# A change to a kernel

A Trainium2 kernel in raw Bass for eight cores. Each change is traced through the code before it is run; then its result is given, and at the end why.

## The inputs

From the reference program:

~~~python
kernel_name = 'mk_seq_postln_d1_jaxref_1024_0634b2'
def setup_inputs(seed: int = 0):
    np.random.seed(seed)
    _w = jnp.asarray
    def _L0_attn_setup():
        import jax, jax.numpy as jnp
        import numpy as np
        B, S, E, H, D = (2, 2048, 1024, 16, 64)
        key = jax.random.key(seed)
        ks = jax.random.split(key, 9)
        sc = 0.02
        return {'x': jax.random.normal(ks[0], (B, S, E), dtype=jnp.float32), 'Wq': jax.random.normal(ks[1], (H, E, D), dtype=jnp.float32) * sc, 'bq': jax.random.normal(ks[2], (H, D), dtype=jnp.float32) * sc, 'Wk': jax.random.normal(ks[3], (H, E, D), dtype=jnp.float32) * sc, 'bk': jax.random.normal(ks[4], (H, D), dtype=jnp.float32) * sc, 'Wv': jax.random.normal(ks[5], (H, E, D), dtype=jnp.float32) * sc, 'bv': jax.random.normal(ks[6], (H, D), dtype=jnp.float32) * sc, 'Wo': jax.random.normal(ks[7], (E, E), dtype=jnp.float32) * sc, 'bo': jax.random.normal(ks[8], (E,), dtype=jnp.float32) * sc}
    _L0_attn_in = _L0_attn_setup()
    def _L0_ffn_setup():
        import jax, jax.numpy as jnp
        import numpy as np
        DIM = 1024
        HIDDEN = 3072
        SCALE = 1.0 / 127.0
        def _dequant(w_int, dtype):
            return w_int.astype(dtype) * jnp.asarray(SCALE, dtype)
        key = jax.random.key(seed)
        k_x, k_g, k_u, k_d = jax.random.split(key, 4)
        x = jax.random.normal(k_x, (4, 2048, DIM), dtype=jnp.float32)
        w_gate = jax.random.randint(k_g, (HIDDEN, DIM), -127, 128, dtype=jnp.int32)
        w_up = jax.random.randint(k_u, (HIDDEN, DIM), -127, 128, dtype=jnp.int32)
        w_down = jax.random.randint(k_d, (DIM, HIDDEN), -127, 128, dtype=jnp.int32)
        return {'x': x, 'w_gate': w_gate, 'w_up': w_up, 'w_down': w_down}
    _L0_ffn_in = _L0_ffn_setup()
    _d = {
        "L0_attn_x": _L0_attn_in["x"],
        "L0_attn_Wq": _L0_attn_in["Wq"],
        "L0_attn_bq": _L0_attn_in["bq"],
        "L0_attn_Wk": _L0_attn_in["Wk"],
        "L0_attn_bk": _L0_attn_in["bk"],
        "L0_attn_Wv": _L0_attn_in["Wv"],
        "L0_attn_bv": _L0_attn_in["bv"],
        "L0_attn_Wo": _L0_attn_in["Wo"],
        "L0_attn_bo": _L0_attn_in["bo"],
        "L0_ffn_w_gate": _L0_ffn_in["w_gate"],
        "L0_ffn_w_up": _L0_ffn_in["w_up"],
        "L0_ffn_w_down": _L0_ffn_in["w_down"],
    }
    _x0 = _d["L0_attn_x"]
    _d["L0_attn_x"] = jax.random.normal(jax.random.fold_in(jax.random.key(seed), 1), (4, 4096, 1024), dtype=_x0.dtype)
    del _x0
    return _d
~~~

## The kernel

This version passes the check below. Parts that the changes do not touch are left out, as marked.

~~~python
import itertools
import numpy as np
import ml_dtypes
from contextlib import ExitStack
import concourse.bass as bass
import concourse.mybir as mybir
from concourse.bass_utils import run_bass_kernel_spmd
F32 = mybir.dt.float32
BF16 = mybir.dt.bfloat16
I32 = mybir.dt.int32
AF = mybir.ActivationFunctionType
ALU = mybir.AluOpType
SEQ, EMB, NHEAD, DHEAD, HID = 4096, 1024, 16, 64, 3072
NPAIR, NEC, NHC = 8, 8, 24
NTC = SEQ // 128
NQ = 2176
SCALE = 0.125
FS2 = 1.0 / (127.0 * 127.0)
EPS = 1e-5
NSLOT = 11
STEP = 2
LAG = 16
PROJECTED = 7
NROWS = 7
NOUT = 4
SBUF0 = 16512
KB = 1024
class Role:
    def __init__(self, rows, sets, parts, ny2):
        self.rows = rows
        self.n = sum(b - a for a, b in rows)
        self.keys = max(b for _, b in rows)
        self.chunks = self.keys // 128
        self.xblocks = [(k, min(512, self.keys - k)) for k in range(0, self.keys, 512)]
        self.blocks = []
        self.spans = []
        q0 = 0
        for a, b in rows:
            self.blocks += [(q0 + r - a, min(256, b - r), r // 128) for r in range(a, b, 256)]
            for a1, b1 in ((a, min(b, 1024)), (max(a, 1024), b)):
                self.spans += [(q0 + r - a, min(512, b1 - r)) for r in range(a1, b1, 512)]
            q0 += b - a
        self.sets = sets
        self.nset = sum(sets)
        self.parts = parts
        self.ny2 = ny2
    def key(self, q):
        for a, b in self.rows:
            if q < b - a:
                return a + q
            q -= b - a
ROLES = (Role(((768, 2944),), (9, 8), (384, 512), 3),
         Role(((0, 768), (2944, 4096)), (8, 7), (512, 448), 4))
class Plan:
    SCORES, PRODUCTS, CHANGE, EXP, MASK, EVICT, DIVIDE, STATS, NORM = 1, 0.28, 0.5, 4.72, 1.5, 3.5, 3.2, 3.6, 4
    LINK = 1.2
    def __init__(self, role):
        self.role = role
        self.quarters = []
        self.block_end = []
        for p in range(NPAIR):
            for b, (_, n, k0) in enumerate(role.blocks):
                for kc in range(k0 + n // 128):
                    for qt in range(max(kc - k0, 0), n // 128):
                        self.quarters.append((p, b, kc, qt))
                self.block_end.append(len(self.quarters) - 1)
        n = len(self.quarters)
        self.tiles = [range(h, min(h + 4, n)) for h in range(0, n, 4)]
        ends = sorted({t[-1] for t in self.tiles} | set(self.block_end))
        self.pv_count = {h: i + 1 for i, h in enumerate(ends)}
        self.steps = -(-len(self.tiles) // STEP)
        self.masked = {}
        self.for_scores = {}
        self.for_products = {}
        self.need = {}
        for h, (p, b, kc, qt) in enumerate(self.quarters):
            if self.diagonal(h):
                self.masked.setdefault(h // 4, len(self.masked))
            span = b if p == 0 else max(j for j, (q0, _) in enumerate(role.spans) if q0 <= role.blocks[b][0])
            for u in (('K', p, kc // 4), ('Q', p, span)):
                if u not in self.need:
                    self.for_scores.setdefault(h, []).append(u)
                    self.need[u] = h // (4 * STEP)
            u = ('V', p // 2, kc // 2)
            if u not in self.need:
                self.for_products.setdefault(h, []).append(u)
                self.need[u] = h // (4 * STEP) + 1
        self.units = []
        self.unit_no = {}
        self.first_of = set()
        self.bank = []
        self.before = []
# ... lines 93 to 97 left out
        self.pass_end = []
        q0 = 0
        for half, part in enumerate(role.parts):
            q1 = q0 + 128 * role.sets[half]
            parts = range(q0, q1, part)
            early = range(4) if half == 0 else range(0)
            for q in parts:
                self.waves += [(half * NHC + i, q, part) for i in early]
            for i in range(len(early), NHC):
                self.waves += [(half * NHC + i, q, part) for q in parts]
            self.pass_end.append(len(self.waves) - 1)
            q0 = q1
        first = self._first_units()
        for i, u in enumerate(first):
            self._unit(*u, bank=i % 3)
        self.nfirst = len(first)
        self._attention()
        self._network()
    def size(self, u):
        if u[0] == 'K':
            return self.role.xblocks[u[2]][1] // 64
        if u[0] == 'Q':
            return self.q_rows(u)[1] // 64
        if u[0] == 'V':
            return 4 * len(self.v_chunks(u))
        return dict(W=8, Y=24, T=2)[u[0]]
    def q_rows(self, u):
        return self.role.blocks[u[2]][:2] if u[1] == 0 else self.role.spans[u[2]]
    def v_chunks(self, u):
        return range(2 * u[2], min(2 * u[2] + 2, self.role.chunks))
    def diagonal(self, h):
        _, b, kc, qt = self.quarters[h]
        return kc == self.role.blocks[b][2] + qt
    def _first_units(self):
        if self.role is ROLES[0]:
            return [('K', 0, 0), ('V', 0, 0), ('V', 0, 1), ('K', 1, 0), ('K', 0, 1), ('Q', 0, 0), ('V', 0, 2),
                    ('V', 0, 3)]
        out = []
        for i in range(7):
            out += [('K', 0, i), ('V', 0, 2 * i), ('V', 0, 2 * i + 1)]
            if i == 0:
                out += [('K', 1, 0), ('Q', 0, 0), ('Q', 0, 1)]
            else:
                out += [('K', 1, i)]
            if i == 1:
                out += [('Q', 0, 2)]
        return out + [('Q', 0, 3)]
    def _attention(self):
        n, nb = len(self.tiles), len(self.role.blocks)
        shares = self._shares()
        norms = {}
# ... lines 149 to 154 left out
        def on_dve(when, long, what):
            nonlocal dve
            for x in sorted(x for x in later if x[0] <= when):
                later.remove(x)
                dve = max(dve, x[0]) + x[1]
                self.dve.append(x[2])
                if x[2][0] == 'M':
                    mask_end[x[2][1]] = dve + self.LINK
            if what:
                dve = max(dve, when) + long
                self.dve.append(what)
            return dve + self.LINK
        def seen(h):
            m = h // 4
            if not self.diagonal(h):
                return exp_end[m] + self.LINK
            if m not in mask_end:
                when, long, _ = next(x for x in later if x[2] == ('M', m))
                return max(dve, when) + long + self.LINK
            return mask_end[m]
        for g in range(self.steps):
            here = range(STEP * g, min(STEP * g + STEP, n))
            begin = max(clock, exp_end.get(STEP * g - 3, 0))
            for m in here:
                clock = max(clock, exp_end.get(m - 3, 0)) + self.SCORES
                act = exp_end[m] = max(act, clock) + self.EXP
                self.pe.append(('S', m))
                self.act.append(('X', m))
                if m in self.masked:
                    later.append((act + self.LINK, self.MASK * sum(self.diagonal(h) for h in self.tiles[m]),
                                  ('M', m)))
            for qt in norms.get(g - 1, ()):
                self.act.append(('R', qt))
                later.append((act + 4, self.NORM, ('N', qt)))
            clock += self.CHANGE
            for m in range(max(STEP * g - STEP, 0), STEP * g):
                ready += self.tiles[m]
            queue = list(shares.get(g, ()))
            while queue or ready and (clock < begin + STEP * self.EXP or len(ready) > LAG):
                on_dve(clock, 0, None)
                may_u = queue and (queue[0][1] > 0 or clock >= bank_free)
                p_time = 0
                if ready:
                    p_time = seen(ready[0])
                    if self._first(ready[0]):
                        p_time = max(p_time, o_free)
                may_p = ready and clock >= p_time
                border = any(self._first(h) for h in ready[1:])
                if not may_u and not may_p:
                    if not queue and self._first(ready[0]) and g < self.steps - 1:
                        break
                    clock = min(([bank_free] if queue else []) + ([p_time] if ready else []))
                elif may_u and not (may_p and border):
                    u, first, last = queue.pop(0)
                    if first == 0:
                        self._new(*u)
                        done = self.quarters[ready[0]] if ready else self.quarters[4 * STEP * g]
                        assert u[0] != 'V' or done[0] >= 2 * u[1] - 2, u
                        assert u[0] != 'W' or ('P', self.block_end[nb * 7 + u[1] // 2]) in self.pe, u
                    no = self.unit_no[u]
                    self.pe.append(('U', (no, first, last)))
                    clock += last - first
                    if last == self.size(u):
                        bank_free = on_dve(clock + self.LINK, self.EVICT, ('E', no))
                        if u[0] == 'W':
                            later.append((dve + 0.1, self.STATS, ('A', no)))
                        if u[0] == 'W' and u[2] == 1:
                            norms.setdefault(g, []).append(u[1])
                else:
                    h = ready.pop(0)
                    block = self._products(h)
                    clock += self.PRODUCTS
                    if block is not None:
                        o_free = on_dve(clock + self.LINK, self.DIVIDE, ('D', block))
            clock += self.CHANGE
        self.late_p = ready + [h for m in here for h in self.tiles[m]]
        on_dve(max([x[0] for x in later], default=0), 0, None)
        done = {what for what in self.dve if what[0] == 'N'}
        self.late = [qt for g in sorted(norms) for qt in norms[g] if ('N', qt) not in done]
    def _first(self, h):
        return self.quarters[h][2:] == (0, 0)
    def _products(self, h):
        self.pe.append(('P', h))
        if h not in self.block_end:
            return None
        return self.block_end.index(h)
    def _shares(self):
        out = {}
        nb = len(self.role.blocks)
        def last_step(p):
            return self.block_end[nb * p + nb - 1] // (4 * STEP)
        units = []
        for u, need in self.need.items():
            if u in self.unit_no:
                continue
            kind, a, i = u
            first = 0
            if kind in 'KQ' and a >= 2:
                first = last_step(a - 2)
            elif kind == 'V' and a >= 2:
                first = last_step(2 * a - 3) + 5
            units.append((first, need, u))
        begin = last_step(NPAIR - 2) + PROJECTED
        units = [(first, min(need, begin), u) for first, need, u in units]
        self._spread(out, sorted(units, key=lambda x: x[1]), range(begin))
        rows = []
        for qt in range(NROWS):
            first = self.block_end[nb * (NPAIR - 1) + qt // 2] // (4 * STEP) + 6
            rows += [(first, self.steps, ('W', qt, 0)), (first, self.steps, ('W', qt, 1))]
            if qt:
                rows.append((first, self.steps, ('T', qt - 1)))
        self._spread(out, rows, range(begin, self.steps))
        return out
    def _spread(self, out, units, steps):
        units = list(units)
        flow = [self.size(u) for _, _, u in units]
        left = 0
        needs = [need for _, need, _ in units]
        now, done = None, 0
        for g in steps:
            here = out[g] = []
            total, rate = 0, 0.0
            for need, size in zip(needs, flow):
                total += size
                rate = max(rate, total / max(need - g, 1))
            left += rate
            for k, size in enumerate(flow):
                part = min(size, rate)
                flow[k] -= part
                rate -= part
            while now or units:
                must = (now or units[0])[1] <= g + 1
                if not now:
                    may = [x for x in units if x[0] <= g]
                    if not may or left < 2 and not must:
                        break
                    now = may[0]
                    units.remove(now)
                size = self.size(now[2])
                share = size - done if must or left >= size - done - 2.5 or size < 8 else 4
                here.append((now[2], done, done + share))
                done += share
                left -= share
                if done < size:
                    break
                assert g < now[1], (g, now)
                now, done = None, 0
                if left < 8 and not (units and units[0][1] <= g + 1):
                    break
        assert not units and not now
    def _waves(self, *ws):
        for w in ws:
            self.pe.append(('G', w))
            self.act.append(('G', w))
            self.dve.append(('H', w))
    def _network(self):
        role = self.role
        ring = itertools.cycle((4, 3, 0))
        def unit(*u):
            self._unit(*u, bank=next(ring))
# ... lines 315 to 321 left out
        for qt in self.late:
# ... lines 323 to 325 left out
        w = 0
        for qt in range(NROWS, role.nset):
            if qt > NROWS:
                unit('W', qt, 0)
# ... lines 330 to 334 left out
            w += 1
        unit('T', role.nset - 2)
        self.dve.append(('N', role.nset - 1))
        self._waves(w, w + 1, w + 2)
        unit('T', role.nset - 1)
        w += 3
        q0 = 0
        for half in range(2):
            self._waves(*range(w, self.pass_end[half] + 1))
            w = self.pass_end[half] + 1
            for qt in range(q0, q0 + role.sets[half]):
                unit('Y', qt, 0)
                if qt > q0:
                    self.dve.append(('N', role.nset + qt - 1))
                unit('Y', qt, 1)
                self.act.append(('R', role.nset + qt))
            if half == 0:
                self._waves(w)
                w += 1
            self.dve.append(('N', role.nset + qt))
            q0 += role.sets[half]
    def _new(self, *unit, bank=0):
        no = self.unit_no[unit] = len(self.units)
        if unit[:2] not in {u[:2] for u in self.units}:
            self.first_of.add(unit)
        self.units.append(unit)
        self.bank.append(bank)
        self.before.append(self.last_in[bank])
        self.last_in[bank] = no
        return no
    def _unit(self, *unit, bank=0):
        u = self._new(*unit, bank=bank)
        self.pe.append(('U', (u, 0, self.size(unit))))
        self.dve.append(('E', u))
        if unit[0] in 'WY':
            self.dve.append(('A', u))
    def done(self, *unit):
        return self.unit_no[unit] + 1
    def all_done(self, kind, a):
        return max(no for no, u in enumerate(self.units) if u[:2] == (kind, a)) + 1
def build():
    nc = bass.Bass("TRN2", target_bir_lowering=False)
    es = ExitStack()
    d = {}
    for name, shape, dt in [
        ('x', (8, 128, NEC, 512), F32), ('xq', (NQ, EMB), F32),
        ('wq', (NPAIR, 128, NEC, 128), F32), ('wk', (NPAIR, 128, NEC, 128), F32),
        ('wv', (4, 128, NEC, 256), F32), ('wo', (128, NPAIR, EMB), F32),
        ('bq', (128, NPAIR), F32), ('bk', (128, NPAIR), F32),
        ('bo', (128, EMB), F32), ('bv', (128, 4, 256), F32),
        ('wg', (NHC, 128, NEC, 128), I32), ('wu', (NHC, 128, NEC, 128), I32),
        ('wd', (128, NHC, EMB), I32),
        ('mk', (128, 128), BF16), ('ident', (128, 128), BF16), ('role', (1, 1), I32),
    ]:
        d[name] = nc.dram_tensor(name, list(shape), dt, kind="ExternalInput").ap()
    y = nc.dram_tensor('y', [NQ, EMB], F32, kind="ExternalOutput").ap()
    es.enter_context(nc.sbuf_tensor('arena', [128, 207 * KB], mybir.dt.uint8))
    ps_s = [es.enter_context(nc.psum_tensor(f'ps_s{i}', [128, 2, 512], F32)) for i in range(3)]
    ps_u = es.enter_context(nc.psum_tensor('ps_u', [128, 512], F32))
    bank_o = es.enter_context(nc.psum_tensor('bank_o', [128, 512], F32))
    ps_o = bank_o[:, 0:260].rearrange("p (q h f) -> p q h f", q=2, h=2)
    unit_banks = [ps_u[:], ps_s[2][:, 0, :], ps_s[2][:, 1, :], ps_s[0][:, 0, :], ps_s[0][:, 1, :]]
    def sem(name):
        return es.enter_context(nc.semaphore(name))
# ... lines 399 to 432 left out
    def place(name, kb, shape, dt):
        return nc.alloc_sbuf_tensor_at(name, list(shape), dt, offset=SBUF0 + int(kb * KB))
    wgb = place('wgb', 80, [128, 4, NEC, 128], BF16)
    wub = place('wub', 88, [128, 4, NEC, 128], BF16)
    V2 = place('V2', 96, [128, 2, NTC, 4, 65], BF16)
    wo_sb = place('wo_sb', 96, [128, NPAIR, EMB], BF16)
    x01 = place('x01', 80, [128, NEC, 1024], BF16)
    wq_sb = place('wq_sb', 152.5, [128, 2, NEC, 128], BF16)
    wk_sb = place('wk_sb', 156.5, [128, 2, NEC, 128], BF16)
    wv_sb = place('wv_sb', 160.5, [128, 2, NEC, 256], BF16)
    xq_sb = [place(f'xq_sb{i}', kb, [128, EMB], F32)
             for i, kb in enumerate((160.5, 164.5, 191.5, 195.5, 199.5, 64, 68, 72, 76, 52, 56, 60))]
    PT = place('PT', 168.5, [128, NSLOT, 2, 512], BF16)
    o_nat = place('o_nat', 203.5, [128, NOUT, 2, 128], BF16)
    gs = place('gs', 203.5, [128, 2, 512], BF16)
    ident = place('ident_sb', 206, [128, 128], BF16)
    mask_sb = place('mask_sb', 206.25, [128, 128], BF16)
    bv_sb = place('bv_sb', 199.5, [128, 4, 256], F32)
    rec = place('rec', 206.5, [128, 2, 2, 2], F32)
    bq_sb = place('bq_sb', 206.6875, [128, NPAIR], F32)
    bk_sb = place('bk_sb', 206.71875, [128, NPAIR], F32)
    eps_sb = place('eps_sb', 206.75, [128, 1], F32)
    st = place('st', 206.78125, [128, 2, 2, 6], F32)
    mv = place('mv', 206.875, [128, 2, 2], F32)
    ln_sb = place('ln_sb', 206.90625, [128, 2, 1], F32)
    rs = place('rs', 206.9375, [128, 2, 1], F32)
    consts = [('bq', bq_sb), ('bk', bk_sb), ('mk', mask_sb), ('ident', ident)]
    def programs(r):
        role = ROLES[r]
        plan = Plan(role)
        nq, ny2, nblock = role.n, role.ny2, len(role.blocks)
        ntile = len(plan.tiles)
        rows_pass = 128 * max(role.sets)
        def place(name, kb, shape, dt):
            return nc.alloc_sbuf_tensor_at(f'{name}_{r}', list(shape), dt, offset=SBUF0 + int(kb * KB))
        o_allT = place('o_allT', 0, [128, NPAIR, nq], BF16)
        x1T = place('x1T', 0, [128, NEC, nq], BF16)
        x2 = place('x2', (34, 32)[r], [128, NEC, role.keys - 1024], BF16)
        x1 = place('x1', (34, 32)[r], [128, role.nset, EMB], BF16)
        y2 = place('y2', (68, 64)[r], [128, ny2, EMB], F32)
        y1 = place('y1', (124, 129)[r], [128, 2, (1280, EMB)[r]], F32)[:, :, 0:EMB]
        hT = place('hT', 96, [128, NHC, rows_pass], BF16)
        K2T = place('K2T', 129, [128, 2, role.keys], BF16)
        Q2T = place('Q2T', (140.5, 145)[r], [128, 2, nq], BF16)
        wd_sb = place('wd_sb', (150, 144)[r], [128, NHC, EMB], BF16)
        def xT(ec, k, n):
            return x01[:, ec, k:k + n] if k + n <= 1024 else x2[:, ec, k - 1024:k + n - 1024]
        def hslot(hc):
            return (hc + 8) % NHC
        def pass_row(q):
            return q if q < 128 * role.sets[0] else q - 128 * role.sets[0]
        def xq_slot(qt):
            return qt if qt < 12 else qt - 8
        def block_rows(b):
            return b // nblock, *role.blocks[b % nblock][:2]
        def ot_count(b):
            return 16 * (b // NOUT + 1)
        def sync_program(sp):
            for b in range(NPAIR * nblock):
                sp.wait_ge(sem_o, b + 1)
                p, q, n = block_rows(b)
                sp.dma_start(o_allT[:, p, q:q + n].rearrange("p (q k) -> p q k", k=128),
                             o_nat[:, b % NOUT, 0:n // 128].rearrange("p q f -> p (q f)"),
                             transpose=True).then_inc(sem_ot[b % NOUT], 16)
            last = role.nset - 1
            for j in range(last):
                sp.wait_ge(sem_n, role.nset + j + 1)
                sp.dma_start(y[j * 128:(j + 1) * 128], y2[:, j % ny2]).then_inc(sem_y[j % ny2], 16)
            sp.wait_ge(sem_n, role.nset + last + 1)
            sp.dma_start(y[last * 128:(last + 1) * 128, 0:512], y2[:, last % ny2, 0:512]).then_inc(sem_last[0], 16)
            for i in range(ny2):
                sp.wait_ge(sem_y[i], 16 * len(range(i, last, ny2)))
        def gpsimd_program(pool):
            def load_qk(p):
                if p >= 2:
                    pool.wait_ge(sem_unit, plan.all_done('K', p - 2))
                    pool.wait_ge(sem_unit, plan.all_done('Q', p - 2))
                pool.dma_start(wk_sb[:, p % 2], d['wk'][p]).then_inc(sem_wk[p % 2], 16)
                pool.dma_start(wq_sb[:, p % 2], d['wq'][p]).then_inc(sem_wq[p % 2], 16)
            def load_v(g):
                if g >= 2:
                    pool.wait_ge(sem_unit, plan.all_done('V', g - 2))
                pool.dma_start(wv_sb[:, g % 2], d['wv'][g]).then_inc(sem_wv[g % 2], 16)
            def load_x(b):
                k, n = role.xblocks[b]
                pool.dma_start(x2[:, :, k - 1024:k + n - 1024], d['x'][b][:, :, 0:n]).then_inc(sem_xin[b], 16)
            def load_bo(qt):
                pool.dma_start(xq_sb[xq_slot(qt)][:], d['bo']).then_inc(sem_bo[xq_slot(qt)], 16)
            def add_rows(qt):
                slot = xq_slot(qt)
                pool.wait_ge(sem_bo[slot], 16 * (qt // 12 + 1))
                pool.dma_start(xq_sb[slot][:], d['xq'][qt * 128:(qt + 1) * 128],
                               accum_op=ALU.add).then_inc(sem_xq[slot], 16)
            def load_gu(i):
                if i >= 4:
                    pool.wait_ge(sem_u, max(w for w, x in enumerate(plan.waves) if x[0] == i - 4) + 1)
                hc = i % NHC
                pool.dma_start(wgb[:, i % 4], d['wg'][hc]).then_inc(sem_wgu[i % 4], 16)
                pool.dma_start(wub[:, i % 4], d['wu'][hc]).then_inc(sem_wgu[i % 4], 16)
# ... lines 532 to 534 left out
            for a in range(2):
                pool.memset(V2[:, a, :, :, 64:65], 1.0).then_inc(sem_preset, 1)
            for b in range(3, len(role.xblocks)):
                load_x(b)
            if r == 0:
# ... lines 540 to 545 left out
            load_v(3)
            for p in range(4, NPAIR):
                load_qk(p)
            pool.wait_ge(sem_pv, plan.pv_count[plan.block_end[nblock * 6 - 1]])
            pool.dma_start(wo_sb[:], d['wo']).then_inc(sem_wo, 16)
            pool.wait_ge(sem_ev, plan.all_done('V', 3))
# ... lines 552 to 561 left out
            for qt in range(5, 12):
                add_rows(qt)
            for qt in range(12, role.nset):
                pool.wait_ge(sem_ev, plan.done('W', xq_slot(qt), 1))
                load_bo(qt)
                add_rows(qt)
            def load_wd(c):
                pool.dma_start(wd_sb[:, 4 * c:4 * c + 4], d['wd'][:, 4 * c:4 * c + 4]).then_inc(sem_wd, 16)
            pool.wait_ge(sem_pv, len(plan.pv_count))
            for c in range(3):
                load_wd(c)
            load_gu(4)
            for c in range(3, 6):
                load_wd(c)
                load_gu(2 + c)
            for i in range(8, 2 * NHC):
                load_gu(i)
        def tensor_program(pe):
            def busy(n):
                for _ in range(n):
                    pe.matmul(ps_s[0][:, 0, :], PT[:, 0, 0, 0:128], PT[:, 0, 0, :], start=True, stop=True)
            seen_exp = seen_ev = seen_o = seen_ot = 0
            def project(unit, ps, first, last):
                kind, a, i = unit
                size = plan.size(unit)
                if kind == 'K':
                    if first == 0:
                        if unit in plan.first_of:
                            pe.wait_ge(sem_wk[a % 2], 16 * (a // 2 + 1))
# ... lines 591 to 594 left out
                    k, n = role.xblocks[i]
                    for ec in range(NEC * first // size, NEC * last // size):
                        if a == 0 and i == 0 and ec % 2 == 0:
                            if ec:
                                busy(5)
                            pe.wait_ge(sem_x0[ec // 2], 16)
                        inst = pe.matmul(ps[:, 0:n], wk_sb[:, a % 2, ec, :], xT(ec, k, n),
                                         start=(ec == 0), stop=(ec == NEC - 1))
                elif kind == 'Q':
                    q0, n = plan.q_rows(unit)
                    k = role.key(q0)
                    if first == 0:
                        if unit in plan.first_of:
                            pe.wait_ge(sem_wq[a % 2], 16 * (a // 2 + 1))
                        if a == 0 and k + n > 512:
                            pe.wait_ge(sem_xin[(k + n - 1) // 512], 16)
                    for ec in range(NEC * first // size, NEC * last // size):
                        inst = pe.matmul(ps[:, 0:n], wq_sb[:, a % 2, ec, :], xT(ec, k, n),
                                         start=(ec == 0), stop=(ec == NEC - 1))
                else:
                    if first == 0 and unit in plan.first_of:
                        if a == 0:
                            busy(8)
                        pe.wait_ge(sem_wv[a % 2], 16 * (a // 2 + 1))
                    for j in range(2 * first, 2 * last):
                        h, ec = j // NEC, j % NEC
                        c = 2 * i + h
                        inst = pe.matmul(ps[:, h * 256:(h + 1) * 256],
                                         xT(ec, c * 128, 128),
                                         wv_sb[:, a % 2, ec, :],
                                         start=(ec == 0), stop=(ec == NEC - 1))
                return inst
            def rows_out(unit, ps, first, last):
                nonlocal seen_ot
                _, qt, half = unit
                if unit == ('W', 0, 0):
                    pe.wait_ge(sem_wo, 16)
                b = nblock * 7 + qt // 2
                if b >= seen_ot:
                    seen_ot = b + 1
                    if qt == 0:
                        for i in range(b - NOUT + 1, b):
                            pe.wait_ge(sem_ot[i % NOUT], ot_count(i))
                    pe.wait_ge(sem_ot[b % NOUT], ot_count(b))
                for hdc in range(first, last):
                    inst = pe.matmul(ps, o_allT[:, hdc, qt * 128:(qt + 1) * 128],
                                     wo_sb[:, hdc, half * 512:(half + 1) * 512],
                                     start=(hdc == 0), stop=(hdc == NPAIR - 1))
                return inst
            def transposed(qt, ps):
                pe.wait_ge(sem_n, qt + 1)
                out = ps.bitcast(BF16).rearrange("p (e k) -> p e k", k=128)
                for ec in range(NEC):
                    inst = pe.transpose(out[:, ec, :], x1[:, qt, ec * 128:(ec + 1) * 128], ident[:])
                return inst
            def down(unit, ps):
                _, qt, half = unit
                if qt == 0 and half == 0:
                    pe.wait_ge(sem_wd, 16 * 6)
                if half == 0:
                    last = max(w for w, (i, q, n) in enumerate(plan.waves)
                               if q <= 128 * qt + 127 < q + n and i % NHC == NHC - 1)
                    pe.wait_ge(sem_h, last + 1)
                q = pass_row(128 * qt)
                for hc in range(NHC):
                    inst = pe.matmul(ps, hT[:, hslot(hc), q:q + 128],
                                     wd_sb[:, hc, half * 512:(half + 1) * 512],
                                     start=(hc == 0), stop=(hc == NHC - 1))
                return inst
            def scores(m):
                nonlocal seen_exp, seen_ev
                if m - 2 > seen_exp:
                    seen_exp = m - 2
                    pe.wait_ge(sem_exp, m - 2)
# ... lines 669 to 672 left out
                while h <= plan.tiles[m][-1]:
                    p, b, kc, qt = plan.quarters[h]
                    n = 2 if h < plan.tiles[m][-1] and plan.quarters[h + 1][:3] == (p, b, kc) else 1
                    for k in range(n):
                        for u in plan.for_scores.get(h + k, ()):
                            if plan.done(*u) > seen_ev:
                                seen_ev = plan.done(*u)
                                pe.wait_ge(sem_ev, plan.done(*u))
                    c, q = 128 * (h % 4), role.blocks[b][0] + 128 * qt
                    for i in range(2):
                        rows = slice(64 * i, 64 * i + 64)
                        inst = pe.matmul(ps_s[m % 3][:, i, c:c + 128 * n],
                                         K2T[rows, p % 2, kc * 128:(kc + 1) * 128],
                                         Q2T[rows, p % 2, q:q + 128 * n],
                                         start=True, stop=True, tile_position=(64 * i, 0))
                    h += n
                inst.then_inc(sem_s, 1)
            def products(h):
# ... lines 691 to 693 left out
                if h == 0:
                    pe.wait_ge(sem_preset, 3)
                if kc == 0 and qt == 0 and nblock * p + b > seen_o:
                    seen_o = nblock * p + b
                    pe.wait_ge(sem_o, nblock * p + b)
                for u in plan.for_products.get(h, ()):
                    if plan.done(*u) > seen_ev:
                        seen_ev = plan.done(*u)
                        pe.wait_ge(sem_ev, plan.done(*u))
                if plan.diagonal(h):
                    if not any(plan.diagonal(k) for k in range(4 * m, h)):
                        seen_exp = max(seen_exp, m + 1)
                        pe.wait_ge(sem_mask, plan.masked[m] + 1)
                elif m + 1 > seen_exp:
# ... lines 708 to 717 left out
            def wave(w):
                nonlocal seen_ev
                i, q, n = plan.waves[w]
                hc = i % NHC
                if w == 0:
                    pe.wait_ge(sem_exp, ntile)
                if w == min(k for k, x in enumerate(plan.waves) if x[0] == i):
                    pe.wait_ge(sem_wgu[i % 4], 32 * (i // 4 + 1))
                if hc == 0 and plan.done('T', (q + n - 1) // 128) > seen_ev:
# ... lines 727 to 740 left out
            for what, no in plan.pe:
                if what == 'U':
                    no, first, last = no
                    unit, ps = plan.units[no], unit_banks[plan.bank[no]]
                    if first == 0 and plan.before[no] is not None and plan.before[no] + 1 > seen_ev:
                        seen_ev = plan.before[no] + 1
                        pe.wait_ge(sem_ev, seen_ev)
                    if first == 0 and plan.bank[no] >= 3 and (ntile - 1) // 3 * 3 + 1 > seen_exp:
                        seen_exp = (ntile - 1) // 3 * 3 + 1
                        pe.wait_ge(sem_exp, seen_exp)
                    if unit[0] == 'W':
                        inst = rows_out(unit, ps, first, last)
                    elif unit[0] == 'T':
                        inst = transposed(unit[1], ps)
                    elif unit[0] == 'Y':
                        inst = down(unit, ps)
                    else:
                        inst = project(unit, ps, first, last)
                    if last == plan.size(unit):
                        inst.then_inc(sem_unit, 1)
                elif what == 'S':
                    scores(no)
                elif what == 'P':
                    products(no)
                else:
                    wave(no)
        def scalar_program(act):
            act.wait_ge(sem_preset, 3)
            for what, no in plan.act:
# ... lines 770 to 775 left out
                elif what == 'R':
# ... lines 777 to 780 left out
                    act.activation(rs[:, no % 2], ln_sb[:, no % 2], AF.Exp,
                                   scale=-0.5).then_inc(sem_rs, 1)
                else:
                    if no < 2:
                        for b in range(NPAIR * nblock - NOUT, NPAIR * nblock):
                            if b % NOUT // 2 == no:
                                act.wait_ge(sem_ot[b % NOUT], ot_count(b))
# ... lines 788 to 791 left out
                    act.activation(gs[:, no % 2, 0:n], ps_s[1 + no % 2][:, 0, 0:n], AF.Silu,
                                   scale=1.0 / 127.0).then_inc(sem_silu, 1)
            last = role.nset - 1
            act.wait_ge(sem_n, 2 * role.nset + 1)
            act.dma_start(y[last * 128:(last + 1) * 128, 512:EMB], y2[:, last % ny2, 512:EMB]).then_inc(sem_last[1], 16)
        def vector_program(dve):
            def project(unit, ps):
# ... lines 799 to 803 left out
                elif kind == 'Q':
                    q, n = plan.q_rows(unit)
                    dve.tensor_scalar(Q2T[:, a % 2, q:q + n], ps[:, 0:n],
                                      bq_sb[:, a:a + 1], None, ALU.add).then_inc(sem_ev, 1)
                else:
                    c = plan.v_chunks(unit)
                    if a < 2 and unit in plan.first_of:
                        dve.wait_ge(sem_bv[a], 16)
                    dve.tensor_add(V2[:, a % 2, c[0]:c[-1] + 1, :, 0:64],
                                   ps[:, 0:256 * len(c)].rearrange("p (c h f) -> p c h f", h=4, f=64),
                                   bv_sb[:, a].rearrange("p (h f) -> p h f", f=64).unsqueeze(1)
                                   .broadcast_to([128, len(c), 4, 64])).then_inc(sem_ev, 1)
            def normalised(b):
                dve.wait_ge(sem_pv, plan.pv_count[plan.block_end[b]])
                n = block_rows(b)[2] // 128
                dve.reciprocal(rec[:, b % 2, 0:n], ps_o[:, 0:n, :, 64]).then_inc(sem_rec, 1)
                if b >= NOUT:
                    dve.wait_ge(sem_ot[b % NOUT], ot_count(b - NOUT))
                dve.wait_ge(sem_rec, b + 1)
                dve.tensor_mul(o_nat[:, b % NOUT, 0:n].rearrange("p q (h f) -> p q h f", f=64),
                               ps_o[:, 0:n, :, 0:64],
                               rec[:, b % 2, 0:n].unsqueeze(3).broadcast_to([128, n, 2, 64])).then_inc(sem_o, 1)
            def statistics(row, half, norm):
                dve.bn_stats(st[:, norm % 2, half, :], row).then_inc(sem_bn, 1)
                if half == 1:
                    dve.wait_ge(sem_bn, 2 * norm + 2)
                    dve.bn_aggr(mv[:, norm % 2, :], st[:, norm % 2]).then_inc(sem_mv, 1)
            def rows_out(unit, ps, no):
                _, qt, half = unit
                cols = slice(half * 512, (half + 1) * 512)
                if half == 0:
                    dve.wait_ge(sem_xq[xq_slot(qt)], 16 * (qt // 12 + 1))
                    if qt >= 2:
                        dve.wait_ge(sem_n, qt - 1)
                dve.tensor_add(y1[:, qt % 2, cols], ps, xq_sb[xq_slot(qt)][:, cols]).then_inc(sem_ev, 1)
            def down(unit, ps, no):
                _, qt, half = unit
                cols = slice(half * 512, (half + 1) * 512)
                if half == 0 and qt >= ny2:
                    dve.wait_ge(sem_y[qt % ny2], 16 * (qt // ny2))
                dve.scalar_tensor_tensor(y2[:, qt % ny2, cols], ps, FS2, x1[:, qt, cols],
                                         ALU.mult, ALU.add).then_inc(sem_ev, 1)
            dve.wait_ge(sem_const, 16 * len(consts))
            for what, no in plan.dve:
                if what == 'E':
# ... lines 849 to 857 left out
                    elif unit[0] == 'Y':
                        down(unit, ps, no)
                    else:
                        project(unit, ps)
                elif what == 'A':
# ... lines 863 to 865 left out
                    if kind == 'W':
                        statistics(y1[:, qt % 2, cols], half, qt)
                    else:
                        statistics(y2[:, qt % ny2, cols], half, role.nset + qt)
                elif what == 'M':
                    dve.wait_ge(sem_exp, no + 1)
# ... lines 872 to 879 left out
                elif what == 'N':
                    dve.wait_ge(sem_rs, no + 1)
                    if no < role.nset:
                        src, dst = y1[:, no % 2], x1[:, no]
                    else:
                        src = dst = y2[:, (no - role.nset) % ny2]
                    for cols in ((slice(0, EMB),) if no < 2 * role.nset - 1 else (slice(0, 512), slice(512, EMB))):
                        dve.tensor_scalar(dst[:, cols], src[:, cols], mv[:, no % 2, 0:1], rs[:, no % 2],
                                          ALU.subtract, ALU.mult).then_inc(sem_n, 1)
                else:
                    i, q, n = plan.waves[no]
                    dve.wait_ge(sem_u, no + 1)
# ... lines 892 to 894 left out
                    q = pass_row(q)
                    dve.tensor_mul(hT[:, hslot(i % NHC), q:q + n], ps_s[1 + no % 2][:, 1, 0:n],
                                   gs[:, no % 2, 0:n]).then_inc(sem_h, 1)
        return sync_program, gpsimd_program, tensor_program, scalar_program, vector_program
# ... lines 899 to 901 left out
        def _(sp):
            for name, dst in consts:
                sp.dma_start(dst[:], d[name]).then_inc(sem_const, 16)
            sp.dma_start(bv_sb[:, 0], d['bv'][:, 0]).then_inc(sem_bv[0], 16)
            role = sp.alloc_register('role_sp')
            sp.reg_load(role, d['role'][0:1, 0:1])
            with sp.If_eq(role, 1):
                roles[1][0](sp)
            with sp.Else():
                roles[0][0](sp)
            for i in range(2):
                sp.wait_ge(sem_last[i], 16)
# ... lines 914 to 931 left out
        def _(pe):
            role = pe.alloc_register('role_pe')
            pe.reg_load(role, d['role'][0:1, 0:1])
            pe.wait_ge(sem_zero, 1)
            for _ in range(24):
                pe.matmul(ps_s[0][:, 0, :], PT[:, 0, 0, 0:128], PT[:, 0, 0, :], start=True, stop=True)
            with pe.If_eq(role, 1):
                roles[1][2](pe)
            with pe.Else():
                roles[0][2](pe)
        @block.scalar
        def _(act):
            role = act.alloc_register('role_act')
            act.reg_load(role, d['role'][0:1, 0:1])
            with act.If_eq(role, 1):
                roles[1][3](act)
            with act.Else():
                roles[0][3](act)
        @block.vector
        def _(dve):
            role = dve.alloc_register('role_dve')
            dve.reg_load(role, d['role'][0:1, 0:1])
            dve.memset(PT[:, 0, 0, :], 0.0).then_inc(sem_zero, 1)
            with dve.If_eq(role, 1):
                roles[1][4](dve)
            with dve.Else():
                roles[0][4](dve)
    es.close()
    return nc
def _prep_shared(inp):
# ... lines 962 to 973 left out
    def qk_tiles(W):
        fm = np.ascontiguousarray(np.transpose(W, (1, 0, 2)).reshape(EMB, EMB))
        out = np.empty((NPAIR, 128, NEC, 128), np.float32)
        for p in range(NPAIR):
            blk = fm[:, 128 * p:128 * (p + 1)]
            out[p] = blk.reshape(NEC, 128, 128).transpose(1, 0, 2)
        return np.ascontiguousarray(out)
# ... lines 981 to 1000 left out
def own_rows(r):
    return np.concatenate([np.arange(a, b) for a, b in ROLES[r].rows])
# ... lines 1003 to 1025 left out
~~~

## The check

Each version is built for the chip and then run in the instruction-level simulator with its race detector on. The run must end, and the outputs must be finite and agree with the reference within bounds. A version can fail by a data race, a semaphore race, a deadlock, NaN or inf, wrong values, a read of memory that it has not written, or a refusal by the build. The simulator fills memory that was never written with NaN and refuses most reads of bytes that still belong to an earlier tile.

## Change 1, to the kernel above

~~~diff
--- before.py
+++ after.py
@@ -13,7 +13,7 @@
 SEQ, EMB, NHEAD, DHEAD, HID = 4096, 1024, 16, 64, 3072
 NPAIR, NEC, NHC = 8, 8, 24
 NTC = SEQ // 128
-NQ = 2176
+NQ = 2304
 SCALE = 0.125
 FS2 = 1.0 / (127.0 * 127.0)
 EPS = 1e-5
@@ -36,8 +36,8 @@
         self.spans = []
         q0 = 0
         for a, b in rows:
-            self.blocks += [(q0 + r - a, min(256, b - r), r // 128) for r in range(a, b, 256)]
             for a1, b1 in ((a, min(b, 1024)), (max(a, 1024), b)):
+                self.blocks += [(q0 + r - a, min(256, b1 - r), r // 128) for r in range(a1, b1, 256)]
                 self.spans += [(q0 + r - a, min(512, b1 - r)) for r in range(a1, b1, 512)]
             q0 += b - a
         self.sets = sets
@@ -49,8 +49,8 @@
             if q < b - a:
                 return a + q
             q -= b - a
-ROLES = (Role(((768, 2944),), (9, 8), (384, 512), 3),
-         Role(((0, 768), (2944, 4096)), (8, 7), (512, 448), 4))
+ROLES = (Role(((384, 2688),), (9, 9), (384, 384), 2),
+         Role(((0, 384), (2688, 4096)), (7, 7), (448, 448), 4))
 class Plan:
     SCORES, PRODUCTS, CHANGE, EXP, MASK, EVICT, DIVIDE, STATS, NORM = 1, 0.28, 0.5, 4.72, 1.5, 3.5, 3.2, 3.6, 4
     LINK = 1.2
@@ -467,13 +467,13 @@
             return nc.alloc_sbuf_tensor_at(f'{name}_{r}', list(shape), dt, offset=SBUF0 + int(kb * KB))
         o_allT = place('o_allT', 0, [128, NPAIR, nq], BF16)
         x1T = place('x1T', 0, [128, NEC, nq], BF16)
-        x2 = place('x2', (34, 32)[r], [128, NEC, role.keys - 1024], BF16)
-        x1 = place('x1', (34, 32)[r], [128, role.nset, EMB], BF16)
-        y2 = place('y2', (68, 64)[r], [128, ny2, EMB], F32)
+        x2 = place('x2', (36, 32)[r], [128, NEC, role.keys - 1024], BF16)
+        x1 = place('x1', (36, 32)[r], [128, role.nset, EMB], BF16)
+        y2 = place('y2', (72, 64)[r], [128, ny2, EMB], F32)
         y1 = place('y1', (124, 129)[r], [128, 2, (1280, EMB)[r]], F32)[:, :, 0:EMB]
         hT = place('hT', 96, [128, NHC, rows_pass], BF16)
         K2T = place('K2T', 129, [128, 2, role.keys], BF16)
-        Q2T = place('Q2T', (140.5, 145)[r], [128, 2, nq], BF16)
+        Q2T = place('Q2T', (140, 145)[r], [128, 2, nq], BF16)
         wd_sb = place('wd_sb', (150, 144)[r], [128, NHC, EMB], BF16)
         def xT(ec, k, n):
             return x01[:, ec, k:k + n] if k + n <= 1024 else x2[:, ec, k - 1024:k + n - 1024]
~~~

### Trace

1. The diff, in order.
   - `NQ` 2176 to 2304: rows of `xq` and `y`.
   - `Role.blocks`: blocks now also break at key 1024 and at each range end.
   - `ROLES`: new rows, `sets`, `parts` and `ny2`. This moves `nset`, the block count, the waves, the `xq_sb` slots and the `sem_ot` counts.
   - `x2`, `x1`, `y2` and `Q2T` move for role 0.

2. Shapes, role 0.
   - Rows 384 to 2688 give n = 2304 and `nset` 18; `keys` is 2688, so there are 21 chunks.
   - Blocks (q0, n, k0): (0,256,3), (256,256,5), (512,128,7), (640,256,8), (896,256,10), and so on to (1920,256,18), (2176,128,20). `nblock` is 10.
   - Spans start at 0, 512 (n=128), 640, 1152, 1664, 2176 (n=128).

   Shapes, role 1.
   - n = 384 + 1408 = 1792, `nset` 14.
   - Blocks: (0,256,0), (256,128,2), (384,256,21), (640,256,23), (896,256,25), (1152,256,27), (1408,256,29), (1664,128,31). `nblock` is 8.
   - Both n fit in `NQ`.

3. Can an operand of `xT` straddle key 1024? The span at q 512 covers keys 896 to 1024, and the next starts at 1024. Role 0's pair-0 blocks break there too. Each read stays in `x01` or `x2`, so this closes.

4. Space, in KiB, role 0.
   - `o_allT` is 8·2304·2 = 36, at 0 to 36.
   - `x2` is 8·1664·2 = 26, at 36 to 62.
   - `x1` is 18·2 = 36, at 36 to 72.
   - `y2` is 2·4 = 8, at 72 to 80, where `wgb` begins.
   - `K2T` is 10.5, at 129 to 139.5; `Q2T` is 9, at 140 to 149.
   - `hT` is 24·1152·2 = 54, at 96 to 150, where `wd_sb` begins.

   In role 1, `K2T` ends at 145 and `Q2T` at 152, below `wq_sb` at 152.5. No placement runs out of the arena.

5. Do the plan's assertions hold? In role 0, block 0 has 9 quarters, so Q(0,1) has need 1. At g = 0 its `must` is true, the whole size is issued, and `assert g < now[1]` reads 0 < 1. In role 1 the first 8 quarters need Q(0,0), Q(0,1) and Q(0,2), all in `_first_units`. The sizes 2 and 6 are below 8, so they are issued whole. The printed assertions give no refusal.

6. Does role 1's Q(0,2) hang? Its key is now 2688, so PE waits on `sem_xin[5]` early. The pool issues `for b in range(3, len(role.xblocks)): load_x(b)` right after its memsets, and `load_x` waits for no unit. Lines 532 to 534 are left out; the printed lines show a stall, not a cycle.

7. Which transposes does `rows_out` on PE wait for? It uses `b = nblock * 7 + qt // 2`, which equates row tile qt with block qt//2. That held when every block except the last had 256 rows. In role 1 the second block now has 128 rows:
   - qt 0, 1 lie in block 0 and qt 2 in block 1, as waited for;
   - qt 3 covers rows 384 to 512, in block 2, but 3//2 = 1;
   - qt 5 covers rows 640 to 768, in block 3, but 5//2 = 2.

   For W(3,0), `b` = 57. It was already waited for at qt 2, so `seen_ot` is 58 and no wait is issued. The matmul at hdc = 7 reads `o_allT[:, 7, 384:512]`, written by the DMA transpose of block 58.

8. Is block 58 ordered by another wait? Its semaphore is `sem_ot[2]`, with count 16·(14+1) = 240. At qt 0 PE waited for blocks 53 to 56, which takes `sem_ot[2]` only to 224. W(2,*) added `sem_ot[1]` for 57. The Trainium skill's DMA page says completion is not FIFO per issuing engine, so 57 says nothing of 58, and 58 is issued later anyway.

9. Is there a transitive order through VectorE? `normalised(b)` waits for `ot_count(b - NOUT)`, so the division of block 62 implies transpose 58. PE sees that only after D(62). Quarters per pair are 3, 3, 45, 49, 53, 57, 61, 32 = 303, so pair 7 starts at quarter 2121 and block 62 ends at 2391, step 298.

   The rows spread from `begin` = 2120//8 + 7 = 272 to 303. Their sizes are 14·8 + 6·2 = 124, a rate of 4 per step. W(3,0) has 16 + 18 + 18 = 52 before it, so it starts near step 285. That is 13 steps earlier, more than `LAG` = 16 quarters could move it.

   ScalarE's waits on `sem_ot` come with waves 0 and 1, after attention. The printed lines leave this read unordered against the DMA write: a race, even if the transpose finished early in simulated time.

10. Correcting the extent for late rows: the waits of waves 0 and 1, and the divisions of later blocks, may order many of the mismatched late tiles. Lines 330 to 334 are left out, so these are not counted. In role 0, W(5,0) falls near step 218, where block 77 is also divided, so that case is close. Role 1's case does not depend on it.

11. `xq_sb` slots in role 0. `xq_slot(qt)` gives 12 to 4, and so on to 16 to 8; the new qt 17 maps to slot 9, at 52 to 56 KiB. `x1` row j sits at 36 + 2j, so rows 8 and 9 occupy exactly 52 to 56.

    For qt 17 the pool waits only `sem_ev >= done('W', 9, 1)`, then runs `load_bo(17)` and `add_rows(17)`. N(9) writes `x1[9]` after the statistics of W(9,1), so that wait does not order it with the DMA. T(8) and T(9) read these rows too, and `down` reads `x1[:, qt, cols]` for rows 8 and 9 much later. The old `nset` of 17 stopped at slot 8. This is an unordered write, and it also destroys two residual rows on one order or another.

12. Remaining places. ScalarE's last-four-block waits use 76 to 79 in role 0 and 60 to 63 in role 1, consistent with the counts. With `ny2` 2, `sem_y` indices 0 and 1 match `j % ny2`. In role 1, parts of 448 make tile 3 straddle two waves; `down` takes the later wave by its last row, so that closes.

13. Forecast. Nothing printed refuses the build or closes a wait cycle. Two unordered accesses exist: PE's read of `o_allT` for role 1's row tile 3 without the transpose's semaphore, met first among role 1's output rows, and role 0's DMA into `xq_sb[9]` over live `x1` rows. The second would also give wrong values, but the race detector should stop the run before outputs are compared.

Verdict before the run: it fails with a data race (chance of passing: 3 in 100).

### Result

The version failed with a data race.

~~~text
RaceCondition: Single-core race (core 0)
READ(x1_0_80) without proper synchronization with prior op WRITE(xq_sb9_60) that updates sem_bo9 to 32, but this READ only waited on sem_bo9 >= 16. The prior op is SDMA packets on SWDGE queue 0 (qPoolDynamic) engines 0,1,2,3,4,5,6,7,8,9,10,11,12,13,14,15 (#73 on engine 0).
Prior Instruction I-832 :  PL DMACopy out=[dt.float32@xq_sb9_60_set:[[1024, 128], [1, 1024]]] in=[dt.float32@bo_set:[[1024, 128], [1, 1024]]] queue=qPoolDynamic mode=Copy oob_is_err=True cce_op=AluOpType.bypass single_packet=False ant_dge_precooked=False  update:S[sem_bo9]+=16
Current Instruction I-23548 :  PE Matmult out=[dt.bfloat16@ps_s0_set:[[2048, 128], [1, 128]]] in=[dt.bfloat16@ident_sb_66_set:[[128, 128], [1, 128]], dt.bfloat16@x1_0_80_set+8192:[[18432, 128], [1, 128]]] start_tensor_calc=True stop_tensor_calc=True is_transpose=True tile_size=(128, 128) tile_position=(0, 0) 
~~~

## Trying a fix

Step 11 found it: `T(8)` reads `x1_0` from element 8192, row 8, against `load_bo(17)` raising `sem_bo9` to 32. Qt 9 also meets `N(8)` there, so slot 9 needs space outside `x1`; `wq_sb` serves if `wd_sb` waits. Step 7's block lookup is mended too.

~~~diff
--- before.py
+++ after.py
@@ -45,4 +45,6 @@
         self.parts = parts
         self.ny2 = ny2
+    def block_of(self, qt):
+        return max(j for j, (q0, _, _) in enumerate(self.blocks) if q0 <= 128 * qt)
     def key(self, q):
         for a, b in self.rows:
@@ -211,5 +213,5 @@
                         done = self.quarters[ready[0]] if ready else self.quarters[4 * STEP * g]
                         assert u[0] != 'V' or done[0] >= 2 * u[1] - 2, u
-                        assert u[0] != 'W' or ('P', self.block_end[nb * 7 + u[1] // 2]) in self.pe, u
+                        assert u[0] != 'W' or ('P', self.block_end[nb * 7 + self.role.block_of(u[1])]) in self.pe, u
                     no = self.unit_no[u]
                     self.pe.append(('U', (no, first, last)))
@@ -260,5 +262,5 @@
         rows = []
         for qt in range(NROWS):
-            first = self.block_end[nb * (NPAIR - 1) + qt // 2] // (4 * STEP) + 6
+            first = self.block_end[nb * (NPAIR - 1) + self.role.block_of(qt)] // (4 * STEP) + 6
             rows += [(first, self.steps, ('W', qt, 0)), (first, self.steps, ('W', qt, 1))]
             if qt:
@@ -442,5 +444,5 @@
     wv_sb = place('wv_sb', 160.5, [128, 2, NEC, 256], BF16)
     xq_sb = [place(f'xq_sb{i}', kb, [128, EMB], F32)
-             for i, kb in enumerate((160.5, 164.5, 191.5, 195.5, 199.5, 64, 68, 72, 76, 52, 56, 60))]
+             for i, kb in enumerate((160.5, 164.5, 191.5, 195.5, 199.5, 64, 68, 72, 76, 152.5, 56, 60))]
     PT = place('PT', 168.5, [128, NSLOT, 2, 512], BF16)
     o_nat = place('o_nat', 203.5, [128, NOUT, 2, 128], BF16)
@@ -569,4 +571,5 @@
                 pool.dma_start(wd_sb[:, 4 * c:4 * c + 4], d['wd'][:, 4 * c:4 * c + 4]).then_inc(sem_wd, 16)
             pool.wait_ge(sem_pv, len(plan.pv_count))
+            pool.wait_ge(sem_ev, plan.done('W', role.nset - 1, 1))
             for c in range(3):
                 load_wd(c)
@@ -630,5 +633,5 @@
                 if unit == ('W', 0, 0):
                     pe.wait_ge(sem_wo, 16)
-                b = nblock * 7 + qt // 2
+                b = nblock * 7 + role.block_of(qt)
                 if b >= seen_ot:
                     seen_ot = b + 1
~~~

Slot 9 at 152.5 to 156.5 KiB no longer meets `x1`, and slots 10, 11, 5 and 6 cover only rows not yet written at their last use. The new wait keeps `wd_sb` off it; wave 12 in role 0 and wave 8 in role 1, the first to need `load_gu(4)`, follow the last `W`, so no cycle forms. The left-out lines likely wait for all projections before filling slot 9. A hidden fault in them is the main risk. Chance of passing: 77 in 100.

The patched version read memory that it had not written, or went out of bounds.

~~~text
RuntimeError: Attempt to read data for sbuf tensor wo_sb_46 (id: 10) accessed memory that's potentially conflicting with
  - hT_1_93 (line 469, 
~~~

### A second try, on top of the first

The race on `xq_sb9` no longer shows; another fault does, which the first try left. The message, cut after `hT_1_93`, says a read of `wo_sb` meets bytes of role 1's `hT`. `wo_sb` fills 96 to 112 KiB. `hslot(0)` is 8, and `rows_pass` was 1024 with 8 sets, so wave 0 wrote from 96 + 8·2 = 112. The change's `(7,7)` makes `rows_pass` 896 and a slot 1.75 KiB, so wave 0 writes from 110 and `hslot(1)` from 111.75, while W(8,0) and later rows still read `wo_sb` at hdc 7. Role 0's 2.25 KiB slots start wave 0 at 114. A repair can keep slot 8 at or above 112: a floor of 8 on the sets in `rows_pass` does so, and moves nothing in role 0.

~~~diff
--- before.py
+++ after.py
@@ -465,5 +465,5 @@
         nq, ny2, nblock = role.n, role.ny2, len(role.blocks)
         ntile = len(plan.tiles)
-        rows_pass = 128 * max(role.sets)
+        rows_pass = 128 * max(8, *role.sets)
         def place(name, kb, shape, dt):
             return nc.alloc_sbuf_tensor_at(f'{name}_{r}', list(shape), dt, offset=SBUF0 + int(kb * KB))
~~~

Role 1's `hT` becomes 24·1024·2 bytes, 48 KiB, from 96 to 144, where its `wd_sb` begins, as in the passing kernel. Waves 0 to 7 use slots 8 to 11, 112 to 120 KiB, clear of `wo_sb` and of `y1` at 129; waves 8 and 9 use slot 12. `pass_row` stays below 896. Every `hT` index goes by slot, so the wider stride is harmless. A further fault in later passes or left-out lines is the remaining risk. Chance of passing: 80 in 100.

The patched version passed the check.

The run confirms that moving slot 9 clears the race and that `max(8, *role.sets)` clears the `hT` conflict; the patched version was not run on a chip. It cures both and keeps the new split. The pool now waits for the last W before every load of `wd_sb` and before `load_gu(4)`, though only the pieces of `wd_sb` that cover slot 9 need a wait, and in role 1 only for W(9,1). "Qt 9 also meets `N(8)`" guessed at left-out order: row 8 underlies only the half W(9,0) reads. The `block_of` hunks were not tested alone.

## Why change 1 failed

Rule, from the code and the message: a DMA may refill a slot only when every other access to those bytes, by any buffer placed there, is ordered before or after it, and neither side overwrites data that is still needed. The pool's wait for `plan.done('W', xq_slot(qt), 1)` protects the old residual, not `x1`. In the first kernel `nset` was 17, so qt 16 ended at slot 8, 76 KiB, clear of `x1`.

Second rule, from the second run: a buffer indexed by slot keeps clear of a live neighbour only while its pitch does. Role 0's 9 sets and role 1's 8 kept wave 0 at or above 112 KiB before the change.

A chip is harmed by the code's own layout. Row 9, for example, must last from N(9) until `down`, and row tile 17's residual must last until W(17). Whichever write comes last destroys the other's data.

The trace in hindsight. Step 11 decided the first failure, with the exact slot, bytes and missing order, and the run bears it out. Step 1 misstates one detail: the old `range(a, b, 256)` with `min(256, b - r)` already broke blocks at each range end, so only the break at key 1024 is new.

The fault of steps 7 to 9 (`qt // 2` against uneven blocks) was not run to a report. The patched version lacks it, since `rows_out` uses `block_of`.

The trace missed role 1's `hT`. Step 4 compared role 0's `hT` with its neighbours but never took the pitch at 7 sets, and step 13 counted two faults. The first try's run reported this one.

Steps 6 and 10 leaned on left-out lines and said so.

To carry over. When a change raises a tile count that feeds a slot map, moves an overlaid buffer or alters its pitch, compute the byte range of each new slot use in every role. Compare it with every buffer live from the refill's wait until the data is consumed.
